# Reworked start of the attention prologue: relative-key load and transpose, split parameter semaphores, operand padding by DMA, and reordered early waits

A Trainium2 kernel in raw Bass, reviewed for correctness before it was run.

## The reference

~~~python
import numpy as np
import jax
import jax.numpy as jnp
def _softmax(x, axis=-1):
    return jax.nn.softmax(x, axis=axis)
def _gelu(x):
    return jax.nn.gelu(x, approximate=True)
def _silu(x):
    return jax.nn.silu(x)
def _sigmoid(x):
    return jax.nn.sigmoid(x)
def _layernorm(x, axis=-1, eps=1e-05):
    m = jnp.mean(x, axis=axis, keepdims=True)
    v = jnp.var(x, axis=axis, keepdims=True)
    return (x - m) / jnp.sqrt(v + eps)
def _scatter_add(tgt, idx, src, axis=0):
    return tgt.at[idx].add(src)
def _segment_sum(src, seg, n):
    return jax.ops.segment_sum(src, seg, n)
kernel_name = 'mk_sandwich_d1_jaxref_r8_26acef'
def setup_inputs(seed: int=0):
    np.random.seed(seed)
    _w = jnp.asarray
    def _L0_attn_setup():
        import jax, jax.numpy as jnp
        import numpy as np
        B, S, E, H, P = (2, 256, 128, 16, 256)
        HD = E // H
        key = jax.random.key(seed)
        ks = jax.random.split(key, 10)
        std = E ** (-0.5)
        x = jax.random.normal(ks[0], (B, S, E), jnp.float32)
        Wq = jax.random.normal(ks[1], (E, E), jnp.float32) * std
        Wk = jax.random.normal(ks[2], (E, E), jnp.float32) * std
        Wv = jax.random.normal(ks[3], (E, E), jnp.float32) * std
        Wo = jax.random.normal(ks[4], (E, E), jnp.float32) * std
        rel_key = jax.random.normal(ks[5], (P, HD), jnp.float32) * 0.02
        z = jnp.zeros((E,), jnp.float32)
        return {'x': x, 'Wq': Wq, 'bq': z, 'Wk': Wk, 'bk': z, 'Wv': Wv, 'bv': z, 'Wo': Wo, 'bo': z, 'rel_key': rel_key}
    _L0_attn_in = _L0_attn_setup()
    def _L0_ffn_setup():
        import jax, jax.numpy as jnp
        import numpy as np
        D_IN, D_HID = (128, 512)
        def _ternary(key, shape):
            return jax.random.randint(key, shape, -1, 2).astype(jnp.float32)
        def _tlin(x, w, s):
            return jnp.einsum('bsi,oi->bso', x, w) * s
        key = jax.random.key(seed)
        ks = jax.random.split(key, 12)
        inv = lambda fan: 1.0 / np.sqrt(fan).astype(np.float32)
        return {'x': jax.random.normal(ks[0], (4, 256, D_IN), dtype=jnp.float32), 'w1_w': _ternary(ks[1], (D_HID, D_IN)), 'w1_s': jax.random.uniform(ks[2], (D_HID,), dtype=jnp.float32) * inv(D_IN), 'w2_w': _ternary(ks[3], (D_HID, D_IN)), 'w2_s': jax.random.uniform(ks[4], (D_HID,), dtype=jnp.float32) * inv(D_IN), 'h1_w': _ternary(ks[5], (D_HID, D_HID)), 'h1_s': jax.random.uniform(ks[6], (D_HID,), dtype=jnp.float32) * inv(D_HID), 'h2_w': _ternary(ks[7], (D_HID, D_HID)), 'h2_s': jax.random.uniform(ks[8], (D_HID,), dtype=jnp.float32) * inv(D_HID), 'w3_w': _ternary(ks[9], (D_IN, D_HID)), 'w3_s': jax.random.uniform(ks[10], (D_IN,), dtype=jnp.float32) * inv(D_HID)}
    _L0_ffn_in = _L0_ffn_setup()
    _d = {'L0_attn_x': _L0_attn_in['x'], 'L0_attn_Wq': _L0_attn_in['Wq'], 'L0_attn_bq': _L0_attn_in['bq'], 'L0_attn_Wk': _L0_attn_in['Wk'], 'L0_attn_bk': _L0_attn_in['bk'], 'L0_attn_Wv': _L0_attn_in['Wv'], 'L0_attn_bv': _L0_attn_in['bv'], 'L0_attn_Wo': _L0_attn_in['Wo'], 'L0_attn_bo': _L0_attn_in['bo'], 'L0_attn_rel_key': _L0_attn_in['rel_key'], 'L0_ffn_w1_w': _L0_ffn_in['w1_w'], 'L0_ffn_w1_s': _L0_ffn_in['w1_s'], 'L0_ffn_w2_w': _L0_ffn_in['w2_w'], 'L0_ffn_w2_s': _L0_ffn_in['w2_s'], 'L0_ffn_h1_w': _L0_ffn_in['h1_w'], 'L0_ffn_h1_s': _L0_ffn_in['h1_s'], 'L0_ffn_h2_w': _L0_ffn_in['h2_w'], 'L0_ffn_h2_s': _L0_ffn_in['h2_s'], 'L0_ffn_w3_w': _L0_ffn_in['w3_w'], 'L0_ffn_w3_s': _L0_ffn_in['w3_s']}
    _x0 = _d['L0_attn_x']
    _d['L0_attn_x'] = jax.random.normal(jax.random.fold_in(jax.random.key(seed), 1), (4, 1024, 128), dtype=_x0.dtype)
    del _x0
    return _d
def reference(L0_attn_x, L0_attn_Wq, L0_attn_bq, L0_attn_Wk, L0_attn_bk, L0_attn_Wv, L0_attn_bv, L0_attn_Wo, L0_attn_bo, L0_attn_rel_key, L0_ffn_w1_w, L0_ffn_w1_s, L0_ffn_w2_w, L0_ffn_w2_s, L0_ffn_h1_w, L0_ffn_h1_s, L0_ffn_h2_w, L0_ffn_h2_s, L0_ffn_w3_w, L0_ffn_w3_s):
    def _L0_attn_ref(x, Wq, bq, Wk, bk, Wv, bv, Wo, bo, rel_key):
        import jax, jax.numpy as jnp
        import numpy as np
        B, S, E, H, P = (2, 256, 128, 16, 256)
        HD = E // H
        b, s, e = x.shape
        p, hd = rel_key.shape
        h = e // hd
        scale = hd ** (-0.5)
        def split_heads(t):
            return t.reshape(b, s, h, hd).transpose(0, 2, 1, 3)
        q = split_heads(x @ Wq + bq)
        k = split_heads(x @ Wk + bk)
        v = split_heads(x @ Wv + bv)
        scores = jnp.einsum('bhid,bhjd->bhij', q, k)
        rel = jnp.einsum('bhid,pd->bhip', q, rel_key)
        i = jnp.arange(s)[:, None]
        j = jnp.arange(s)[None, :]
        rel_idx = jnp.clip(j - i + p - 1, 0, p - 1)
        bias = jnp.take_along_axis(rel, jnp.broadcast_to(rel_idx[None, None], (b, h, s, s)), axis=3)
        causal = j <= i
        logits = jnp.where(causal[None, None], (scores + bias) * scale, -jnp.inf)
        attn = jax.nn.softmax(logits, axis=-1)
        out = jnp.einsum('bhij,bhjd->bhid', attn, v)
        out = out.transpose(0, 2, 1, 3).reshape(b, s, e)
        return out @ Wo + bo
    def _L0_ffn_ref(x, w1_w, w1_s, w2_w, w2_s, h1_w, h1_s, h2_w, h2_s, w3_w, w3_s):
        import jax, jax.numpy as jnp
        import numpy as np
        D_IN, D_HID = (128, 512)
        def _ternary(key, shape):
            return jax.random.randint(key, shape, -1, 2).astype(jnp.float32)
        def _tlin(x, w, s):
            return jnp.einsum('bsi,oi->bso', x, w) * s
        h = jax.nn.silu(_tlin(x, w1_w, w1_s)) * _tlin(x, w2_w, w2_s)
        h = jax.nn.gelu(_tlin(h, h1_w, h1_s), approximate=False)
        h = jax.nn.gelu(_tlin(h, h2_w, h2_s), approximate=False)
        return _tlin(h, w3_w, w3_s)
    x = L0_attn_x
    x = x + _layernorm(_L0_attn_ref(_layernorm(x, axis=-1), L0_attn_Wq, L0_attn_bq, L0_attn_Wk, L0_attn_bk, L0_attn_Wv, L0_attn_bv, L0_attn_Wo, L0_attn_bo, L0_attn_rel_key), axis=-1)
    x = x + _layernorm(_L0_ffn_ref(_layernorm(x, axis=-1), L0_ffn_w1_w, L0_ffn_w1_s, L0_ffn_w2_w, L0_ffn_w2_s, L0_ffn_h1_w, L0_ffn_h1_s, L0_ffn_h2_w, L0_ffn_h2_s, L0_ffn_w3_w, L0_ffn_w3_s), axis=-1)
    return x
_drawn_inputs = setup_inputs
def setup_inputs(seed=0):
    import zlib
    import numpy as np
    out = dict(_drawn_inputs(seed))
    spreads = {'L0_attn_bq': (0.0, 0.1),
     'L0_attn_bk': (0.0, 0.8),
     'L0_attn_bv': (0.0, 0.1),
     'L0_attn_bo': (0.0, 0.1)}
    factors = {'L0_attn_rel_key': 7.261}
    for name, (base, spread) in spreads.items():
        noise = np.random.default_rng([zlib.crc32(name.encode()), seed]).standard_normal(out[name].shape)
        drawn = base * np.exp(spread * noise) if base else spread * noise
        out[name] = jnp.asarray(drawn.astype(out[name].dtype))
    for name, factor in factors.items():
        out[name] = (out[name] * factor).astype(out[name].dtype)
    return out
~~~

## The kernel before

This version passed the check below.

Parts that the change does not touch are left out, as marked.

~~~python
import concourse.bass as bass
from concourse import mybir
from contextlib import ExitStack
F32 = mybir.dt.float32
F32R = mybir.dt.float32r
BF16 = mybir.dt.bfloat16
ALU = mybir.AluOpType
ACT = mybir.ActivationFunctionType
AX = mybir.AxisListType
B, S, E = 4, 1024, 128
HD, H = 8, 16
P = 256
HID = 512
TOK = B * S
BLK = 128
NB = S // BLK
HG = 4
UNITS = B * H // HG
PARTS = 3
ROWS = PARTS * PARTS * HD
KROWS = 96
EPS = 1e-5
SCALE = float(HD) ** -0.5
LIMIT = 60.0 / SCALE
GAP = 32
MASKED = -1.0e30
PIECES = [
# ... lines 28 to 37 left out
EVEN = 5
NG = len(PIECES)
FIRST = {(0, 4), (0, 5), (EVEN, 5), (EVEN + 1, 4)}
LAST = {(EVEN - 1, 4), (EVEN - 1, 5), (NG - 1, 2), (NG - 1, 3)}
PLAIN = (0, EVEN, EVEN + 1)
MOVED = {1: 0, 2: 2, 4: 4, NG - 1: 0}
FAR = [2 * i for i in range(8)]
NEAR = [2 * i + 3 for i in range(8)]
EVENW, ODDW = 16, 7
EVENB = 8 * EVENW + 2
TCOLS = 4 * BLK
SLOTS = 3
SCOLS = 2 * TCOLS
PBUFS = 4
UH = 2 * HG
NU = B * H // UH
HPS = HG // 2
STEPS = 2 * NG * HPS
ESTEPS = 2 * EVEN * HPS
SETS = 2 * NG
QB = UH * NB
RCH = SCOLS // QB
FILL = BLK // RCH
MCH = 2
MASKS = FILL // MCH
BG = H // HG
DROW = B * H * S
FC = 512
NC = S // FC
NT = FC // 128
NZ = 4
HC = HID // 128
# ... lines 70 to 76 left out
def turns(eng, n, body):
    body(0, True)
    with eng.Fori(1, n) as i:
        body(i, False)
def attention_ffn(nc, x, Wq, bq, Wk, bk, Wv, bv, Wo, bo, rel, w1, s1, w2, s2, h1, sh1, h2, sh2, w3, s3, out):
    with ExitStack() as ctx:
        ctx.enter_context(nc.allow_non_contiguous_dma(reason="small parameters"))
        build(nc, ctx, x, Wq, bq, Wk, bk, Wv, bv, Wo, bo, rel, w1, s1, w2, s2, h1, sh1, h2, sh2, w3, s3, out)
def build(nc, ctx, x, Wq, bq, Wk, bk, Wv, bv, Wo, bo, rel, w1, s1, w2, s2, h1, sh1, h2, sh2, w3, s3, out):
    def sb(name, shape, dt=F32, where=ctx):
        return where.enter_context(nc.sbuf_tensor(name, shape, dt))
    def ps(name, shape, where=ctx):
        return where.enter_context(nc.psum_tensor(name, shape, F32))
    def sem(name):
        return ctx.enter_context(nc.semaphore(name))
    q_dram = nc.dram_tensor("q_dram", [PARTS, HD, B * H, S], BF16, kind="Internal")
    qr_dram = nc.dram_tensor("qr_dram", [PARTS, HD, B * H, S], BF16, kind="Internal")
    k_dram = nc.dram_tensor("k_dram", [HD, PARTS, B * H, S], BF16, kind="Internal")
    m_dram = nc.dram_tensor("m_dram", [PARTS, B * H, S], BF16, kind="Internal")
    g_dram = nc.dram_tensor("g_dram", [HD, PARTS, P], BF16, kind="Internal")
    gx_dram = nc.dram_tensor("gx_dram", [HD, 3], F32, kind="Internal")
    r_dram = nc.dram_tensor("r_dram", [NB, BLK, 4 * BLK], F32, kind="Internal")
# ... lines 99 to 105 left out
    WEIGHTS = [("w1", w1, HC, E), ("w2", w2, HC, E), ("h1", h1, HC, HID), ("h2", h2, HC, HID), ("w3", w3, 1, HID)]
    EARLY = ()
# ... lines 108 to 113 left out
    operands = ExitStack()
    q_sb = [sb(f"q_sb{p}", [KROWS, HG * S], BF16, operands) for p in range(2)]
    q_rows = sb("q_rows", [ROWS, UH * S], BF16, operands)
    k_sb = [sb(f"k_sb{p}", [KROWS, HG * S], BF16, operands) for p in range(2)]
    v_sb = [sb(f"v_sb{p}", [128, NB, HG * 32], F32, operands) for p in range(2)]
    one = ExitStack()
    wq_sb, wk_sb, wv_sb = (sb(n, [128, 128], F32, one) for n in ("wq_sb", "wk_sb", "wv_sb"))
    bq_c, bk_c, r0_c, kb_c = (sb(n, [128, 1], F32, one) for n in ("bq_c", "bk_c", "r0_c", "kb_c"))
    bv_b = sb("bv_b", [128, NB, 128], F32, one)
    rel_t = sb("rel_t", [HD, P], F32, one)
    rel_s = sb("rel_s", [HD, P], F32, one)
    rel_r = sb("rel_r", [HD, P], F32, one)
    rel_p = sb("rel_p", [HD, PARTS, P], BF16, one)
    gx = sb("gx", [HD, 3], F32, one)
    g_ext = sb("g_ext", [128, 3], F32, one)
    hmask = sb("hmask", [128, 2 * GAP], F32, one)
    hneg = sb("hneg", [128, 2 * GAP], F32, one)
    own = sb("own", [128, S], F32, one)
    gap_max = sb("gap_max", [128, B], F32, one)
# ... lines 133 to 143 left out
    q_pos = sb("q_pos", [128, S], F32, one)
    k_ext = sb("k_ext", [128, 2], F32, one)
    k_sel = sb("k_sel", [128, 2, 2 * GAP], F32, one)
    m_neg, m_rest = (sb(n, [H, S], F32, one) for n in ("m_neg", "m_rest"))
    m_parts = sb("m_parts", [H, PARTS, S], BF16, one)
    pone = ExitStack()
    p_tr, p_q, p_k, p_v = (ps(n, [128, S], pone) for n in ("p_tr", "p_q", "p_k", "p_v"))
    s_alone = sem("s_alone")
    s_par = sem("s_par")
    s_gs = sem("s_gs")
    s_gst = sem("s_gst")
    s_gld = sem("s_gld")
    s_rw = sem("s_rw")
    s_pool = sem("s_pool")
    s_xin = sem("s_xin")
    s_ln = sem("s_ln")
    s_std = sem("s_std")
    s_xh = sem("s_xh")
    s_tr = sem("s_tr")
# ... lines 163 to 187 left out
    LNS = 5
    KX = 4
# ... lines 190 to 201 left out
    def load_q(u, hg):
        at = (u * 2 + hg) * (HG * S)
        sp.dma_start(q_sb[hg][0:ROWS, :], ap(q_dram, at,
                     [[DROW, PARTS * HD], [0, PARTS], [1, HG * S]])).then_inc(t_q[hg], 16)
        sp.dma_start(q_sb[hg][ROWS:ROWS + PARTS, :], ap(m_dram, at,
                     [[DROW, PARTS], [1, HG * S]])).then_inc(t_q[hg], 16)
    def load_k(u, hg):
        own = PARTS * HD
        for copy in range(PARTS):
            sp.dma_start(k_sb[hg][copy * own:(copy + 1) * own, :],
                         ap(k_dram, (u * 2 + hg) * (HG * S), [[DROW, own], [1, HG * S]])).then_inc(t_k[hg], 16)
    with nc.Block() as block:
        @block.sync
        def _(sp):
            def tokens(b):
                sp.dma_start(x_all[:, b * S:(b + 1) * S].rearrange("p (t e) -> p t e", e=E),
                             ap(x.tensor, b * (S * E), [[E, 128], [128 * E, NB], [1, E]])).then_inc(s_xin, 16)
            tokens(0)
            for dst, src in ((wq_sb[:, :], Wq), (wk_sb[:, :], Wk), (wv_sb[:, :], Wv),
                             (bq_c[:, :], bq.rearrange("(p a) -> p a", a=1)),
                             (bk_c[:, :], bk.rearrange("(p a) -> p a", a=1)),
                             (r0_c[:, :], ap(rel.tensor, 0, [[0, H], [1, HD], [1, 1]])),
                             (bv_b[:, :, :], ap(bv.tensor, 0, [[0, 128], [0, NB], [1, 128]])),
                             (rel_t[:, :], ap(rel.tensor, 0, [[1, HD], [HD, P]]))):
                sp.dma_start(dst, src).then_inc(s_par, 16)
            sp.wait_ge(s_xin, 16)
            tokens(1)
            sp.wait_ge(s_gs, 9)
            sp.dma_start(g_dram.ap(), rel_p[:, :, :]).then_inc(s_gst, 16)
            sp.dma_start(gx_dram.ap(), gx[:, :]).then_inc(s_gst, 16)
            sp.wait_ge(s_gst, 32)
            sp.dma_start(g_ext[:, :], ap(gx_dram, 0, [[0, H], [3, HD], [1, 3]])).then_inc(s_gld, 16)
            sp.wait_ge(s_pool, 3)
            sp.dma_start(rel_w[0:ROWS, 0:P], ap(g_dram, 0, [[0, PARTS], [P, HD * PARTS], [1, P]])).then_inc(s_rw, 16)
            sp.dma_start(rel_w[0:ROWS, P:P + BLK],
                         ap(g_dram, 0, [[0, PARTS], [P, HD * PARTS], [1, BLK]])).then_inc(s_rw, 16)
            for b in range(2, B):
                sp.wait_ge(s_xin, b * 16)
                tokens(b)
            sp.wait_ge(s_rw, 32)
            def shift(b):
                sp.wait_ge(s_mr, b * 2 + 2)
                sp.dma_start(ap(m_dram, b * (H * S), [[S, H], [DROW, PARTS], [1, S]]), m_parts[:, :, :]).then_inc(s_mst, 16)
            def batch(b, first, last):
                if last:
                    sp.wait_ge(s_pool, 16)
                    sp.wait_ge(s_qst, 16 * PARTS * b)
                    sp.wait_ge(s_kst, 16 * PARTS * b)
                    sp.wait_ge(s_mst, 16 * (b - 1))
                    sp.wait_ge(s_rst, 16 * PARTS * b)
                    sp.dma_start(q_rows[:, :], ap(qr_dram, 0, [[DROW, PARTS * HD], [0, PARTS], [1, UH * S]])).then_inc(t_qr[0], 16)
                    load_k(0, 0)
                    load_q(0, 0)
                if not first:
                    shift(b - 1)
                for part, made in enumerate((s_hi, s_mid, s_low)):
# ... lines 258 to 272 left out
        def _(pool):
            def step(ins, n):
                ins.then_inc(s_pool, 1)
                pool.wait_ge(s_pool, n)
            step(nc.gpsimd.memset(ident[:, :], 0.0), 1)
            step(nc.gpsimd.affine_select(out=ident[:, :], in_=ident[:, :], compare_op=ALU.not_equal, fill=1.0,
                                         base=0, pattern=[[-1, 128]], channel_multiplier=1), 2)
            step(nc.gpsimd.memset(rel_w[64:KROWS, :], 0.0), 3)
            step(nc.gpsimd.memset(hmask[:, :], 1.0), 4)
            step(nc.gpsimd.affine_select(out=hmask[:, :], in_=hmask[:, :], compare_op=ALU.is_ge, fill=0.0,
                                         base=0, pattern=[[0, 2], [-HD, GAP]], channel_multiplier=1), 5)
            step(nc.gpsimd.affine_select(out=hmask[:, :], in_=hmask[:, :], compare_op=ALU.is_ge, fill=0.0,
                                         base=HD - 1, pattern=[[0, 2], [HD, GAP]], channel_multiplier=-1), 6)
            step(nc.gpsimd.memset(hneg[:, :], 0.0), 7)
            step(nc.gpsimd.memset(gap_one[:, :], 0.0), 8)
            for p in range(2):
                step(nc.gpsimd.memset(q_sb[p][64:KROWS, :], 0.0), 9 + 4 * p)
                step(nc.gpsimd.memset(k_sb[p][64:KROWS, :], 1.0), 10 + 4 * p)
                pad = v_sb[p][:, :, :].rearrange("p n (h d) -> p n h d", h=HG)
                step(nc.gpsimd.memset(pad[:, :, :, HD:32], 0.0), 11 + 4 * p)
                step(nc.gpsimd.memset(pad[:, :, :, HD:HD + 1], 1.0), 12 + 4 * p)
            for b in range(B):
                for part, (made, n) in enumerate(((s_hi, b * 2 + 1), (s_mid, b * 2 + 1), (s_low, b * 2 + 1))):
                    pool.wait_ge(made, n)
                    if b > 0 and part == 0:
                        pool.wait_ge(s_rst, 16 * PARTS * b)
                    nc.gpsimd.tensor_copy(q_turned[:, part, :].rearrange("p (r i) -> p r i", i=NB),
                                          q_parts[:, part, :].rearrange("p (i r) -> p r i", i=NB)).then_inc(s_turned, 1)
        @block.vector
        def _(dve):
            def layernorm(b, first, meanwhile=None):
                tile = lambda t: x_all[:, b * S + t * E:b * S + (t + 1) * E] if isinstance(b, int) \
                    else x_all[:, bass.ds(b * S + t * E, E)]
                dve.wait_ge(s_xin, b * 16 + 16)
                for t in range(NB):
                    last = nc.vector.bn_stats(stats[:, t, :], tile(t))
# ... lines 309 to 313 left out
                dve.wait_ge(s_ln, b * LNS + 2)
                nc.vector.tensor_scalar(var_e[:, :], mv[:, :, 1], EPS, None, ALU.add).then_inc(s_ln, 1)
                if meanwhile:
                    meanwhile()
# ... lines 318 to 333 left out
            def shift_rest(b):
                dve.wait_ge(s_mhi, b * 2 + 1)
                nc.vector.tensor_tensor(m_rest[:, :], m_neg[:, :], m_parts[:, 0, :], ALU.subtract).then_inc(s_mr, 1)
            def shift_low(b):
                dve.wait_ge(s_mhi, b * 2 + 2)
                nc.vector.tensor_tensor(m_parts[:, 2, :], m_rest[:, :], m_parts[:, 1, :], ALU.subtract).then_inc(s_mr, 1)
            def batch(b, first, last_batch):
                if not last_batch:
                    layernorm(b + 1, False, None if first else lambda: gap(b - 1))
                elif not first:
                    gap(b - 1)
                if not first:
                    shift_rest(b - 1)
                dve.wait_ge(s_kf, b + 1)
                nc.vector.tensor_reduce(out=k_ext[:, 0:1], in_=kf[:, :], op=ALU.max, axis=AX.X).then_inc(s_kx, 1)
                nc.vector.tensor_reduce(out=k_ext[:, 1:2], in_=kf[:, :], op=ALU.min, axis=AX.X).then_inc(s_kx, 1)
                dve.wait_ge(s_kx, b * KX + 2)
                nc.vector.tensor_tensor(k_ext[:, :], k_ext[:, :], g_ext[:, 0:2], ALU.add).then_inc(s_kx, 1)
                dve.wait_ge(s_kx, b * KX + 3)
                nc.vector.tensor_tensor(k_ext[:, 0:1], k_ext[:, 0:1], k_ext[:, 1:2], ALU.subtract).then_inc(s_kx, 1)
                dve.wait_ge(s_kx, b * KX + 4)
                if not first:
                    dve.wait_ge(s_u, b * 2)
                for e in range(2):
                    last = nc.vector.tensor_scalar(k_sel[:, e, :], hmask[:, :], k_ext[:, e:e + 1], None, ALU.mult)
                last.then_inc(s_sel, 1)
                dve.wait_ge(s_qf, b + 1)
                nc.vector.scalar_tensor_tensor(out=own[:, :], in0=kf[:, :], scalar=g_ext[:, 2:3], in1=qf[:, :],
                                               op0=ALU.add, op1=ALU.mult).then_inc(s_own, 1)
                dve.wait_ge(s_hi, b * 2 + 1)
                nc.vector.tensor_tensor(q_rest[:, :], qf[:, :], q_parts[:, 0, :], ALU.subtract).then_inc(s_rest, 1)
                dve.wait_ge(s_hi, b * 2 + 2)
                nc.vector.tensor_tensor(k_rest[:, :], kf[:, :], k_parts[:, 0, :], ALU.subtract).then_inc(s_rest, 1)
                dve.wait_ge(s_v, b + 1)
                to = vo_all[:, b * (NB * 128):(b + 1) * (NB * 128)] if isinstance(b, int) \
                    else vo_all[:, bass.ds(b * (NB * 128), NB * 128)]
                nc.vector.tensor_tensor(to.rearrange("p (g n x) -> p g n x", g=BG, n=NB),
                                        p_v[:, :].rearrange("p (n g x) -> p g n x", n=NB, g=BG),
                                        bv_b[:, :, :].rearrange("p n (g x) -> p g n x", g=BG), ALU.add).then_inc(s_vst, 1)
                if not first:
                    shift_low(b - 1)
                dve.wait_ge(s_mid, b * 2 + 1)
                nc.vector.tensor_tensor(q_parts[:, 2, :], q_rest[:, :], q_parts[:, 1, :], ALU.subtract).then_inc(s_low, 1)
                dve.wait_ge(s_mid, b * 2 + 2)
                nc.vector.tensor_tensor(k_parts[:, 2, :], k_rest[:, :], k_parts[:, 1, :], ALU.subtract).then_inc(s_low, 1)
            layernorm(0, True)
            dve.wait_ge(s_par, 8 * 16)
            nc.vector.tensor_tensor(kb_c[:, :], bk_c[:, :], r0_c[:, :], ALU.add).then_inc(s_gs, 1)
            nc.vector.tensor_scalar(rel_s[:, :], rel_t[:, :], rel_t[:, 0:1], None, ALU.subtract).then_inc(s_gs, 1)
            dve.wait_ge(s_gs, 2)
            nc.vector.tensor_reduce(out=gx[:, 0:1], in_=rel_s[:, :], op=ALU.max, axis=AX.X).then_inc(s_gs, 1)
            nc.vector.tensor_reduce(out=gx[:, 1:2], in_=rel_s[:, :], op=ALU.min, axis=AX.X).then_inc(s_gs, 1)
            nc.vector.tensor_copy(rel_p[:, 0, :], rel_s[:, :]).then_inc(s_gs, 1)
            dve.wait_ge(s_gs, 5)
            nc.vector.tensor_tensor(rel_r[:, :], rel_s[:, :], rel_p[:, 0, :], ALU.subtract).then_inc(s_gs, 1)
            dve.wait_ge(s_gs, 6)
            nc.vector.tensor_copy(rel_p[:, 1, :], rel_r[:, :]).then_inc(s_gs, 1)
            dve.wait_ge(s_gs, 7)
            nc.vector.tensor_tensor(rel_p[:, 2, :], rel_r[:, :], rel_p[:, 1, :], ALU.subtract).then_inc(s_gs, 1)
            nc.vector.tensor_copy(gx[:, 2:3], rel_s[:, P - 1:P]).then_inc(s_gs, 1)
            dve.wait_ge(s_gld, 16)
            dve.wait_ge(s_pool, 8)
            nc.vector.tensor_scalar(hneg[:, GAP:GAP + H], hmask[:, GAP:GAP + H], -1.0, None, ALU.mult).then_inc(s_gs, 1)
            batches(dve, batch)
            gap(B - 1)
            shift_rest(B - 1)
            dve.wait_ge(s_gap, B)
            nc.vector.tensor_reduce(out=gap_one[GAP:GAP + H, :], in_=gap_max[GAP:GAP + H, :], op=ALU.max,
                                    axis=AX.X).then_inc(s_gap, 1)
            dve.wait_ge(s_gap, B + 1)
            nc.vector.tensor_scalar(gap_any[:, :], gap_one[:, :], LIMIT, None, ALU.is_gt).then_inc(s_gap, 1)
            shift_low(B - 1)
            dve.wait_ge(s_gsum, 1)
            nc.vector.tensor_reduce(out=far_flag[:, :], in_=p_tr[0:1, 0:128], op=ALU.max, axis=AX.X).then_inc(s_gap, 1)
        @block.scalar
        def _(act):
            def root(b):
                act.wait_ge(s_ln, b * LNS + 3)
                nc.scalar.activation(std[:, :], var_e[:, :], ACT.Sqrt).then_inc(s_std, 1)
            def transposed(b, first):
                if not first:
                    act.wait_ge(s_v, b)
                for j in range(2):
                    act.wait_ge(s_tr, b * 2 + j + 1)
                    nc.scalar.activation(xT[:, j * 512:(j + 1) * 512], p_tr[:, j * 512:(j + 1) * 512],
                                         ACT.Identity).then_inc(s_xT, 1)
            def shift_mid(b):
                act.wait_ge(s_mr, b * 2 + 1)
                nc.scalar.activation(m_parts[:, 1, :], m_rest[:, :], ACT.Identity).then_inc(s_mhi, 1)
            def batch(b, first, last_batch):
                if not last_batch:
                    root(b + 1)
                act.wait_ge(s_q, b + 1)
                if not first:
                    act.wait_ge(s_rest, b * 2)
                    act.wait_ge(s_u, b * 2)
                nc.scalar.activation(qf[:, :], p_q[:, :], ACT.Identity, bias=bq_c[:, 0:1]).then_inc(s_qf, 1)
                act.wait_ge(s_k, b + 1)
                nc.scalar.activation(kf[:, :], p_k[:, :], ACT.Identity, bias=kb_c[:, 0:1]).then_inc(s_kf, 1)
                if not last_batch:
                    transposed(b + 1, False)
                if not first:
                    act.wait_ge(s_turned, b * PARTS)
                    act.wait_ge(s_qst, b * (16 * PARTS))
                    act.wait_ge(s_kst, b * (16 * PARTS))
                act.wait_ge(s_qf, b + 1)
                nc.scalar.activation(q_parts[:, 0, :], qf[:, :], ACT.Identity).then_inc(s_hi, 1)
                act.wait_ge(s_kf, b + 1)
                nc.scalar.activation(k_parts[:, 0, :], kf[:, :], ACT.Identity).then_inc(s_hi, 1)
                nc.scalar.activation(q_pos[:, :], qf[:, :], ACT.Relu).then_inc(s_pos, 1)
                if not first:
                    shift_mid(b - 1)
                act.wait_ge(s_rest, b * 2 + 1)
# ... lines 447 to 450 left out
                    act.wait_ge(s_u, b * 2 + j + 1)
                    nc.scalar.activation(m_neg[:, j * 512:(j + 1) * 512], p_tr[0:H, j * 512:(j + 1) * 512],
                                         ACT.Identity, scale=-1.0).then_inc(s_mneg, 1)
                act.wait_ge(s_mneg, b * 2 + 2)
                if not first:
                    act.wait_ge(s_mst, b * 16)
                nc.scalar.activation(m_parts[:, 0, :], m_neg[:, :], ACT.Identity).then_inc(s_mhi, 1)
            root(0)
            transposed(0, True)
            act.wait_ge(s_par, 8 * 16)
            act.wait_ge(s_gs, 1)
            batches(act, batch)
            shift_mid(B - 1)
        @block.tensor
        def _(pe):
            pe.wait_ge(s_pool, 2)
            def transposes(b, first):
                pe.wait_ge(s_xh, b + 1)
                if isinstance(b, int) and b == 1:
                    pe.wait_ge(s_xT, 2)
                elif not first:
                    pe.wait_ge(s_mneg, b * 2 - 2)
                    pe.wait_ge(s_gap, b - 1)
# ... lines 474 to 493 left out
            def bound(b):
# ... lines 495 to 497 left out
                for j in range(2):
                    c = slice(j * 512, (j + 1) * 512)
                    nc.tensor.matmul(p_tr[0:2 * GAP, c], k_sel[:, 0, :], q_pos[:, c], start=True, stop=False)
                    nc.tensor.matmul(p_tr[0:2 * GAP, c], k_sel[:, 1, :], qf[:, c], start=False, stop=False)
                    nc.tensor.matmul(p_tr[0:2 * GAP, c], hneg[:, :], own[:, c], start=False, stop=True).then_inc(s_u, 1)
            def batch(b, first, last_batch):
                if not last_batch:
                    transposes(b + 1, False)
                    project_qk(b + 1, False)
                bound(b)
                if not last_batch:
                    project_v(b + 1, False)
            transposes(0, True)
            pe.wait_ge(s_par, 8 * 16)
            project_qk(0, True)
            project_v(0, True)
            pe.wait_ge(s_gs, 10)
            batches(pe, batch)
            pe.wait_ge(s_mneg, B * 2)
            pe.wait_ge(s_gap, B + 2)
            nc.tensor.matmul(p_tr[0:1, 0:128], gap_any[:, :], ident[:, :], start=True, stop=True).then_inc(s_gsum, 1)
    pone.close()
    one.close()
    largest_scores(nc, sem, ident, rel_w, far_flag, q_sb, q_dram, k_dram, m_dram, r_dram)
    two = ExitStack()
    even_b = sb("even_b", [128, EVENB * BLK], F32, two)
    odd_b = sb("odd_b", [128, UH * ODDW * BLK], F32, two)
    probs = [sb(f"probs{p}", [128, HG, TCOLS], F32, two) for p in range(PBUFS)]
    o_acc = sb("o_acc", [128, 2, S], F32, two)
    o_rcp = sb("o_rcp", [128, HG * NB], F32, two)
# ... lines 528 to 545 left out
    ODD_AT = {1: 0, 2: 1, 4: 2, 5: 3, 8: 4, 9: 5, 11: 6, 13: 7}
    EVEN_AT = {19: 0, 21: 1, 22: 2, 24: 3, 26: 4, 27: 5, 28: 6, 29: 7}
    DVE_ODD = {0: 0, 4: 2, 8: 4, 10: 6}
    DVE_EVEN = {19: 0, 22: 2, 24: 3, 28: 5, 31: 7}
    ACT_ODD = {1: 1, 4: 3, 8: 5, 12: 7}
    ACT_EVEN = {21: 1, 25: 4, 28: 6}
    PV_AT = [5, 7, 8, 9, 11, 14, 17, 18, 20, 21, 25, 26, 27, 28, 33, 34, 36, 37]
    KEEP_AT = {12: 0, 24: 1}
    SUM_AT = {30: 0, STEPS + 1: 1}
    TURN_AT = {30: 0, STEPS + 3: 1}
    NORM_AT = {32: 0, STEPS + 4: 1}
    LATEST = STEPS + 4
    def step(k):
        odd, k = (0, k) if k < ESTEPS else (1, k - ESTEPS)
        per = (NG - EVEN if odd else EVEN) * HPS
        hg, k = divmod(k, per)
        return odd * EVEN + k // HPS, hg, k % HPS
    BIASED = [g not in PLAIN for g in range(NG)]
# ... lines 564 to 578 left out
    SLOT_OF, BEFORE = {}, {}
# ... lines 580 to 586 left out
    CD, CA = {}, {}
# ... lines 588 to 590 left out
    REL = {e: at + 1 for at, e in enumerate(fills)}
# ... lines 592 to 615 left out
    with nc.Block() as block:
        @block.sync
        def _(sp):
# ... lines 619 to 622 left out
            for dst, src in [(wo_sb[:, :], Wo), (bo_b[:, :], ap(bo.tensor, 0, [[0, 128], [1, 128]])),
                             (s3_c[:, :], s3.rearrange("(p a) -> p a", a=1))] + \
                    [(d[:, :], ap(v.tensor, 0, [[1, 128], [128, HC]]))
                     for d, v in ((s1_c, s1), (s2_c, s2), (sh1_c, sh1), (sh2_c, sh2))]:
                sp.dma_start(dst, src).then_inc(a_small, 16)
            for u in range(1, NU):
                for half in range(2):
# ... lines 630 to 636 left out
        def _(pool):
# ... lines 638 to 649 left out
            def widen(u, hg):
# ... lines 651 to 653 left out
                nc.gpsimd.tensor_copy(v_sb[hg][:, :, :].rearrange("p n (h d) -> p n h d", h=HG)[:, :, :, 0:HD],
                                      vo_all[:, at:at + NB * 32].rearrange("p (n h d) -> p n h d", n=NB, h=HG)).then_inc(t_v, 1)
            for u in range(NU):
                for m in range(MASKS):
# ... lines 658 to 749 left out
        def _(dve):
# ... lines 751 to 754 left out
            def columns(slot, col, dims):
                return ap(p_s[slot], col * BLK, [[SCOLS, 128], [TCOLS, 2]] + dims)
            def add(u, k):
                g, hg, hp = step(k)
                h = hg * HG + hp * 2
# ... lines 760 to 795 left out
            def sum_up(u, hg):
                dve.wait_ge(t_pv, u * SETS + (2 * EVEN + (hg + 1) * (NG - EVEN)))
                nc.vector.tensor_tensor(o_acc[:, hg, BLK:S], o_acc[:, hg, BLK:S], p_o[:, BLK:S],
                                        ALU.add).then_inc(t_acc, 1)
            def normalise(u, hg):
                done = u * 2 + hg + 1
# ... lines 802 to 873 left out
def largest_scores(nc, sem, ident, rel_w, far_flag, q_sb, q_dram, k_dram, m_dram, r_dram):
    W = 4 * BLK
    got = ExitStack()
    q_h = got.enter_context(nc.sbuf_tensor("q_h", [ROWS, S], BF16))
    k_h = got.enter_context(nc.sbuf_tensor("k_h", [ROWS, S], BF16))
    terms = got.enter_context(nc.sbuf_tensor("terms", [BLK, NB, W], F32))
    skewed = got.enter_context(nc.sbuf_tensor("skewed", [BLK, NB, 3 * BLK], F32))
    neg_max = got.enter_context(nc.sbuf_tensor("neg_max", [BLK, NB], F32))
    rest = [got.enter_context(nc.sbuf_tensor(f"rest{i}", [NB, BLK], F32)) for i in range(PARTS - 1)]
    parts = got.enter_context(nc.sbuf_tensor("parts", [NB, PARTS, BLK], BF16))
    p_w = [got.enter_context(nc.psum_tensor(f"p_w{i}", [BLK, 2, W], F32)) for i in range(4)]
# ... lines 885 to 897 left out
    HEADS = B * H
    def taken(eng):
        return eng.value_load(far_flag[0:1, 0:1], min_val=0, max_val=1) > 0
    with nc.Block() as block:
        @block.sync
        def _(sp):
# ... lines 904 to 914 left out
            with sp.If(taken(sp)):
                sp.wait_ge(e_zero, 1)
                turns(sp, HEADS, head)
                sp.wait_ge(e_out, 16 * HEADS)
                sp.dma_start(q_sb[0][ROWS:ROWS + PARTS, :], ap(m_dram, 0, [[DROW, PARTS], [1, HG * S]])).then_inc(e_back, 16)
                sp.wait_ge(e_back, 16)
        @block.gpsimd
# ... lines 922 to 929 left out
        def _(pe):
            def head(g, first):
# ... lines 932 to 947 left out
                pe.wait_ge(e_max, g * (2 * NB) + 2 * NB)
                nc.tensor.transpose(p_w[0][0:NB, 0, 0:BLK], neg_max[:, :], ident[:, :]).then_inc(e_tr, 1)
            with pe.If(taken(pe)):
                turns(pe, HEADS, head)
        @block.vector
        def _(dve):
            def head(g, first):
# ... lines 955 to 961 left out
                for i in range(NB):
# ... lines 963 to 967 left out
                    nc.vector.tensor_tensor(tile[:, end - near * BLK:end], tile[:, end - near * BLK:end],
                                            skewed[:, i, (3 - near) * BLK:3 * BLK], ALU.add).then_inc(e_max, 1)
                    dve.wait_ge(e_max, step + 1)
                    nc.vector.tensor_reduce(out=neg_max[:, i:i + 1], in_=tile[:, 0:end], op=ALU.max, axis=AX.X,
                                            negate=True).then_inc(e_max, 1)
# ... lines 973 to 976 left out
                for part in range(PARTS):
                    nc.vector.tensor_copy(parts[:, part, :], source).then_inc(e_part, 1)
                    if part < PARTS - 1:
                        dve.wait_ge(e_part, g * 5 + 2 * part + 1)
                        nc.vector.tensor_tensor(rest[part][:, :], source, parts[:, part, :], ALU.subtract).then_inc(e_part, 1)
                        dve.wait_ge(e_part, g * 5 + 2 * part + 2)
                        source = rest[part][:, :]
# ... lines 984 to 987 left out
def stage3(nc, sb, ps, sem, ident, vo_all, x, out, WEIGHTS, EARLY, wnat, load_weight, a_wl, a_small, wo_sb, bo_b,
# ... lines 989 to 1037 left out
    PRE, POST = 14, 5
# ... lines 1039 to 1049 left out
    TILES = [t for lay in [(0, 0, 0), (0, 0, 1)] + [lay for n in range(B) for lay in layers(n)] for t in layer_tiles(*lay)]
    def ranks(kinds):
        return {t: i + 1 for i, t in enumerate(t for t in TILES if (t[1], t[1] == 0 and t[3]) in kinds)}
    Z = {t: i + 1 for i, t in enumerate(TILES)}
    SILU, GATE = (0, 0), (0, 1)
    HID = ((1, False), (2, False))
    ACTED = ranks((SILU,) + HID)
    GATED = ranks((GATE,))
    GHI = ranks(HID)
    OUTS = ranks(((3, False),))
# ... lines 1060 to 1085 left out
    with nc.Block() as block:
# ... lines 1087 to 1104 left out
        def _(pool):
            def gather(n):
                pool.wait_ge(r_otr, n * NC)
                nc.gpsimd.tensor_copy(o_cur[:, :, :].rearrange("p n (g d) -> p n g d", g=BG), heads_of(n)).then_inc(r_oc, 1)
            def add_x(n):
                pool.wait_ge(r_dv, n * PRE + 8)
                pool.wait_ge(r_x, n * 16 + 16)
                nc.gpsimd.tensor_tensor(x1_rows(n), x1_rows(n), y[:, :, :], ALU.add).then_inc(r_x1, 1)
            def add_x1(n):
                pool.wait_ge(w_dv, n * POST + POST)
                nc.gpsimd.tensor_tensor(res[:, :, :], res[:, :, :], x1_rows(n), ALU.add).then_inc(w_sum, 1)
            def split(n, k):
                for o in range(HC):
                    at = gate(n, k, o)
                    pool.wait_ge(f_mul, at)
                    if n > 0:
                        pool.wait_ge(f_z, Z[n - 1, 3, k, 4, 0])
                    nc.gpsimd.tensor_copy(hid_hi[k][0][:, o, :], act_f[k][:, o, :]).then_inc(f_hi, 1)
                    pool.wait_ge(f_hi, at)
                    nc.gpsimd.tensor_tensor(hid_lo[k][0][:, o, :], act_f[k][:, o, :], hid_hi[k][0][:, o, :].bitcast(F32),
                                            ALU.subtract).then_inc(f_lo0, 1)
            gather(1)
            add_x(0)
# ... lines 1128 to 1140 left out
        def _(pe):
            def weight_bank(i):
# ... lines 1143 to 1151 left out
                last.then_inc(a_w, 1)
            def transposes(dst, src, t0):
                for t in range(NT):
                    last = nc.tensor.transpose(dst[:, t * 128:(t + 1) * 128], src(t0 + t), ident[:, :])
# ... lines 1156 to 1234 left out
            pe.wait_ge(a_low, 2)
            nc.tensor.matmul(p_post[0][0:1, 0:128], low_any[:, :], ident[:, :], start=True, stop=True).then_inc(a_sum, 1)
            pe.wait_ge(a_low, 3)
            low = pe.value_load(low_flag[0:1, 0:1], min_val=0, max_val=1)
# ... lines 1239 to 1246 left out
        def _(act):
            def weight_bank(i):
                w, k, rows = wbanks[i]
                act.wait_ge(a_w, i + 1)
                nc.scalar.activation(whi[w][:, k, :], p_z[i % NZ][:, 0:rows * 128], ACT.Copy).then_inc(a_whi, 1)
            def low_sum(w):
                act.wait_ge(a_wlo, last_bank(w))
# ... lines 1254 to 1257 left out
            def pre_oT(n):
                if n > 0:
                    act.wait_ge(r_y, n * NC)
                for k in range(NC):
                    act.wait_ge(r_otr, n * NC + k + 1)
                    nc.scalar.activation(oT[:, k * FC:(k + 1) * FC], p_pre[k][:, :], ACT.Copy).then_inc(r_oT, 1)
            def pre_root(n, which):
                act.wait_ge(r_dv, n * PRE + (5, 11)[which])
                nc.scalar.activation(sd3[:, :], ve3[:, :], ACT.Sqrt).then_inc(r_sd, 1)
            def post_root(n):
# ... lines 1268 to 1307 left out
            LOW_AFTER = {4: 0, 5: 1, 8: 2}
# ... lines 1309 to 1347 left out
        def _(dve):
            def weight_bank(i):
                w, k, rows = wbanks[i]
                dve.wait_ge(a_whi, i + 1)
                nc.vector.tensor_tensor(wlo[w][:, k, :], p_z[i % NZ][:, 0:rows * 128],
                                        whi[w][:, k, :].bitcast(F32), ALU.subtract).then_inc(a_wlo, 1)
            def statistics(st, mv, ve, src, chain, at):
                for t in range(NB):
                    last = nc.vector.bn_stats(st[:, t, :], src(t))
# ... lines 1357 to 1361 left out
                dve.wait_ge(chain, at + 1)
                nc.vector.tensor_scalar(ve[:, :], mv[:, :, 1], EPS, None, ALU.add).then_inc(chain, 1)
            def normalised(n, which, src):
                at = n * PRE + 6 * (1 + which)
                dve.wait_ge(r_sd, n * 2 + which + 1)
                nc.vector.reciprocal(rs3[:, :], sd3[:, :]).then_inc(r_dv, 1)
                dve.wait_ge(r_dv, at)
# ... lines 1369 to 1375 left out
            def pre_y(n):
                if n > 0:
                    dve.wait_ge(r_xtr, n * NC)
                for k in range(NC):
                    dve.wait_ge(r_y, n * NC + k + 1)
                    nc.vector.tensor_tensor(y[:, k * NT:(k + 1) * NT, :], p_pre[k][:, :].rearrange("p (t e) -> p t e", e=E),
                                            bo_b[:, :].unsqueeze(1).broadcast_to([128, NT, 128]), ALU.add).then_inc(r_dv, 1)
                dve.wait_ge(r_dv, n * PRE + 2)
                statistics(st3, mv3, ve3, lambda t: y[:, t, :], r_dv, n * PRE + 3)
# ... lines 1385 to 1391 left out
            def pre_lo(n):
                for k in range(NC):
                    c = slice(k * FC, (k + 1) * FC)
                    dve.wait_ge(r_hi, n * NC + k + 1)
                    nc.vector.tensor_tensor(x1T_lo[:, c], p_pre[k][:, :], x1T_hi[:, c].bitcast(F32),
                                            ALU.subtract).then_inc(r_lo, 1)
            def post_statistics(n):
                dve.wait_ge(w_tr, n * NC + NC)
# ... lines 1400 to 1419 left out
            def splits(n, l, k):
                for o in range(HC):
                    tile = (n, l, k, l + 1, o)
                    dve.wait_ge(f_ghi, GHI[tile])
                    nc.vector.tensor_tensor(hid_lo[k][l % 2][:, o, :], act_f[k][:, o, :],
                                            hid_hi[k][l % 2][:, o, :].bitcast(F32), ALU.subtract).then_inc(f_lo, 1)
            dve.wait_ge(a_small, 7 * 16)
            weight_bank(0)
# ... lines 1428 to 1441 left out
            dve.wait_ge(a_lowa, len(WEIGHTS))
            nc.vector.tensor_scalar(low_max[:, :], low_max[:, :], 0.0, None, ALU.is_gt).then_inc(a_low, 1)
            dve.wait_ge(a_low, 1)
            nc.vector.tensor_reduce(out=low_any[:, :], in_=low_max[:, :], op=ALU.max, axis=AX.X).then_inc(a_low, 1)
# ... lines 1446 to 1472 left out
_INS = ['L0_attn_x', 'L0_attn_Wq', 'L0_attn_bq', 'L0_attn_Wk', 'L0_attn_bk', 'L0_attn_Wv', 'L0_attn_bv', 'L0_attn_Wo',
        'L0_attn_bo', 'L0_attn_rel_key', 'L0_ffn_w1_w', 'L0_ffn_w1_s', 'L0_ffn_w2_w', 'L0_ffn_w2_s', 'L0_ffn_h1_w',
        'L0_ffn_h1_s', 'L0_ffn_h2_w', 'L0_ffn_h2_s', 'L0_ffn_w3_w', 'L0_ffn_w3_s']
def kernel(**inputs):
# ... lines 1477 to 1482 left out
    for name in _INS:
        a = _np.ascontiguousarray(inputs[name])
        arrays[f"in_{name}_dram"] = a
        args.append(nc.dram_tensor(f"in_{name}_dram", a.shape, _mybir.dt.from_np(a.dtype), kind="ExternalInput").ap())
    args.append(nc.dram_tensor("out_dram", (B, S, E), _mybir.dt.float32, kind="ExternalOutput").ap())
# ... lines 1488 to 1491 left out
~~~

## The change

The prologue is shortened. The relative-key table is loaded in its natural row layout and transposed on the tensor engine into a corner of `p_v`, which replaces an element-by-element transposing load. The weights, the biases and the table get separate semaphores, and the waits on `g_ext` and the second square root move later. The padding rows of `q_sb` and `k_sb` are filled by DMA from a small `pads` tile instead of large Pool memsets, and the second batch of tokens is requested without holding up the sync queue.

~~~diff
--- before.py
+++ after.py
@@ -119,9 +119,10 @@
     one = ExitStack()
     wq_sb, wk_sb, wv_sb = (sb(n, [128, 128], F32, one) for n in ("wq_sb", "wk_sb", "wv_sb"))
     bq_c, bk_c, r0_c, kb_c = (sb(n, [128, 1], F32, one) for n in ("bq_c", "bk_c", "r0_c", "kb_c"))
     bv_b = sb("bv_b", [128, NB, 128], F32, one)
-    rel_t = sb("rel_t", [HD, P], F32, one)
+    rel_n = sb("rel_n", [128, P // 128, HD], F32, one)
+    pads = sb("pads", [128, 2, 512], BF16, one)
     rel_s = sb("rel_s", [HD, P], F32, one)
     rel_r = sb("rel_r", [HD, P], F32, one)
     rel_p = sb("rel_p", [HD, PARTS, P], BF16, one)
     gx = sb("gx", [HD, 3], F32, one)
@@ -149,8 +150,12 @@
     pone = ExitStack()
     p_tr, p_q, p_k, p_v = (ps(n, [128, S], pone) for n in ("p_tr", "p_q", "p_k", "p_v"))
     s_alone = sem("s_alone")
     s_par = sem("s_par")
+    s_wts = sem("s_wts")
+    s_relt = sem("s_relt")
+    s_pads = sem("s_pads")
+    s_gtr = sem("s_gtr")
     s_gs = sem("s_gs")
     s_gst = sem("s_gst")
     s_gld = sem("s_gld")
     s_rw = sem("s_rw")
@@ -216,16 +221,16 @@
             def tokens(b):
                 sp.dma_start(x_all[:, b * S:(b + 1) * S].rearrange("p (t e) -> p t e", e=E),
                              ap(x.tensor, b * (S * E), [[E, 128], [128 * E, NB], [1, E]])).then_inc(s_xin, 16)
             tokens(0)
-            for dst, src in ((wq_sb[:, :], Wq), (wk_sb[:, :], Wk), (wv_sb[:, :], Wv),
-                             (bq_c[:, :], bq.rearrange("(p a) -> p a", a=1)),
+            sp.dma_start(rel_n[:, :, :], ap(rel.tensor, 0, [[HD, 128], [128 * HD, P // 128], [1, HD]])).then_inc(s_relt, 16)
+            for dst, src in ((wq_sb[:, :], Wq), (wk_sb[:, :], Wk), (wv_sb[:, :], Wv)):
+                sp.dma_start(dst, src).then_inc(s_wts, 16)
+            for dst, src in ((bq_c[:, :], bq.rearrange("(p a) -> p a", a=1)),
                              (bk_c[:, :], bk.rearrange("(p a) -> p a", a=1)),
                              (r0_c[:, :], ap(rel.tensor, 0, [[0, H], [1, HD], [1, 1]])),
-                             (bv_b[:, :, :], ap(bv.tensor, 0, [[0, 128], [0, NB], [1, 128]])),
-                             (rel_t[:, :], ap(rel.tensor, 0, [[1, HD], [HD, P]]))):
+                             (bv_b[:, :, :], ap(bv.tensor, 0, [[0, 128], [0, NB], [1, 128]]))):
                 sp.dma_start(dst, src).then_inc(s_par, 16)
-            sp.wait_ge(s_xin, 16)
             tokens(1)
             sp.wait_ge(s_gs, 9)
             sp.dma_start(g_dram.ap(), rel_p[:, :, :]).then_inc(s_gst, 16)
             sp.dma_start(gx_dram.ap(), gx[:, :]).then_inc(s_gst, 16)
@@ -237,15 +242,21 @@
                          ap(g_dram, 0, [[0, PARTS], [P, HD * PARTS], [1, BLK]])).then_inc(s_rw, 16)
             for b in range(2, B):
                 sp.wait_ge(s_xin, b * 16)
                 tokens(b)
+            sp.wait_ge(s_pool, 9)
+            for p in range(2):
+                for rows, dst, which in ((ROWS + PARTS, q_sb[p], 0), (ROWS, k_sb[p], 1)):
+                    n = KROWS - rows
+                    sp.dma_start(ap(dst, rows * (HG * S), [[HG * S, n], [512, HG * S // 512], [1, 512]]),
+                                 ap(pads, which * 512, [[2 * 512, n], [0, HG * S // 512], [1, 512]])).then_inc(s_pads, 16)
+            sp.wait_ge(s_pads, 16 * 4)
             sp.wait_ge(s_rw, 32)
             def shift(b):
                 sp.wait_ge(s_mr, b * 2 + 2)
                 sp.dma_start(ap(m_dram, b * (H * S), [[S, H], [DROW, PARTS], [1, S]]), m_parts[:, :, :]).then_inc(s_mst, 16)
             def batch(b, first, last):
                 if last:
-                    sp.wait_ge(s_pool, 16)
                     sp.wait_ge(s_qst, 16 * PARTS * b)
                     sp.wait_ge(s_kst, 16 * PARTS * b)
                     sp.wait_ge(s_mst, 16 * (b - 1))
                     sp.wait_ge(s_rst, 16 * PARTS * b)
@@ -284,14 +295,14 @@
             step(nc.gpsimd.affine_select(out=hmask[:, :], in_=hmask[:, :], compare_op=ALU.is_ge, fill=0.0,
                                          base=HD - 1, pattern=[[0, 2], [HD, GAP]], channel_multiplier=-1), 6)
             step(nc.gpsimd.memset(hneg[:, :], 0.0), 7)
             step(nc.gpsimd.memset(gap_one[:, :], 0.0), 8)
+            nc.gpsimd.memset(pads[:, 0, :], 0.0)
+            step(nc.gpsimd.memset(pads[:, 1, :], 1.0), 9)
             for p in range(2):
-                step(nc.gpsimd.memset(q_sb[p][64:KROWS, :], 0.0), 9 + 4 * p)
-                step(nc.gpsimd.memset(k_sb[p][64:KROWS, :], 1.0), 10 + 4 * p)
                 pad = v_sb[p][:, :, :].rearrange("p n (h d) -> p n h d", h=HG)
-                step(nc.gpsimd.memset(pad[:, :, :, HD:32], 0.0), 11 + 4 * p)
-                step(nc.gpsimd.memset(pad[:, :, :, HD:HD + 1], 1.0), 12 + 4 * p)
+                step(nc.gpsimd.memset(pad[:, :, :, HD:32], 0.0), 10 + 2 * p)
+                step(nc.gpsimd.memset(pad[:, :, :, HD:HD + 1], 1.0), 11 + 2 * p)
             for b in range(B):
                 for part, (made, n) in enumerate(((s_hi, b * 2 + 1), (s_mid, b * 2 + 1), (s_low, b * 2 + 1))):
                     pool.wait_ge(made, n)
                     if b > 0 and part == 0:
@@ -347,8 +358,10 @@
                 dve.wait_ge(s_kf, b + 1)
                 nc.vector.tensor_reduce(out=k_ext[:, 0:1], in_=kf[:, :], op=ALU.max, axis=AX.X).then_inc(s_kx, 1)
                 nc.vector.tensor_reduce(out=k_ext[:, 1:2], in_=kf[:, :], op=ALU.min, axis=AX.X).then_inc(s_kx, 1)
                 dve.wait_ge(s_kx, b * KX + 2)
+                if first:
+                    dve.wait_ge(s_gld, 16)
                 nc.vector.tensor_tensor(k_ext[:, :], k_ext[:, :], g_ext[:, 0:2], ALU.add).then_inc(s_kx, 1)
                 dve.wait_ge(s_kx, b * KX + 3)
                 nc.vector.tensor_tensor(k_ext[:, 0:1], k_ext[:, 0:1], k_ext[:, 1:2], ALU.subtract).then_inc(s_kx, 1)
                 dve.wait_ge(s_kx, b * KX + 4)
@@ -376,11 +389,13 @@
                 nc.vector.tensor_tensor(q_parts[:, 2, :], q_rest[:, :], q_parts[:, 1, :], ALU.subtract).then_inc(s_low, 1)
                 dve.wait_ge(s_mid, b * 2 + 2)
                 nc.vector.tensor_tensor(k_parts[:, 2, :], k_rest[:, :], k_parts[:, 1, :], ALU.subtract).then_inc(s_low, 1)
             layernorm(0, True)
-            dve.wait_ge(s_par, 8 * 16)
-            nc.vector.tensor_tensor(kb_c[:, :], bk_c[:, :], r0_c[:, :], ALU.add).then_inc(s_gs, 1)
-            nc.vector.tensor_scalar(rel_s[:, :], rel_t[:, :], rel_t[:, 0:1], None, ALU.subtract).then_inc(s_gs, 1)
+            rel_t = p_v[0:HD, 0:P]
+            dve.wait_ge(s_gtr, 1)
+            nc.vector.tensor_copy(gx[:, 2:3], rel_t[:, 0:1]).then_inc(s_gs, 1)
+            dve.wait_ge(s_gs, 1)
+            nc.vector.tensor_scalar(rel_s[:, :], rel_t, gx[:, 2:3], None, ALU.subtract).then_inc(s_gs, 1)
             dve.wait_ge(s_gs, 2)
             nc.vector.tensor_reduce(out=gx[:, 0:1], in_=rel_s[:, :], op=ALU.max, axis=AX.X).then_inc(s_gs, 1)
             nc.vector.tensor_reduce(out=gx[:, 1:2], in_=rel_s[:, :], op=ALU.min, axis=AX.X).then_inc(s_gs, 1)
             nc.vector.tensor_copy(rel_p[:, 0, :], rel_s[:, :]).then_inc(s_gs, 1)
@@ -390,9 +405,10 @@
             nc.vector.tensor_copy(rel_p[:, 1, :], rel_r[:, :]).then_inc(s_gs, 1)
             dve.wait_ge(s_gs, 7)
             nc.vector.tensor_tensor(rel_p[:, 2, :], rel_r[:, :], rel_p[:, 1, :], ALU.subtract).then_inc(s_gs, 1)
             nc.vector.tensor_copy(gx[:, 2:3], rel_s[:, P - 1:P]).then_inc(s_gs, 1)
-            dve.wait_ge(s_gld, 16)
+            dve.wait_ge(s_par, 4 * 16)
+            nc.vector.tensor_tensor(kb_c[:, :], bk_c[:, :], r0_c[:, :], ALU.add).then_inc(s_gs, 1)
             dve.wait_ge(s_pool, 8)
             nc.vector.tensor_scalar(hneg[:, GAP:GAP + H], hmask[:, GAP:GAP + H], -1.0, None, ALU.mult).then_inc(s_gs, 1)
             batches(dve, batch)
             gap(B - 1)
@@ -420,17 +436,19 @@
             def shift_mid(b):
                 act.wait_ge(s_mr, b * 2 + 1)
                 nc.scalar.activation(m_parts[:, 1, :], m_rest[:, :], ACT.Identity).then_inc(s_mhi, 1)
             def batch(b, first, last_batch):
-                if not last_batch:
+                if not first and not last_batch:
                     root(b + 1)
                 act.wait_ge(s_q, b + 1)
                 if not first:
                     act.wait_ge(s_rest, b * 2)
                     act.wait_ge(s_u, b * 2)
                 nc.scalar.activation(qf[:, :], p_q[:, :], ACT.Identity, bias=bq_c[:, 0:1]).then_inc(s_qf, 1)
                 act.wait_ge(s_k, b + 1)
                 nc.scalar.activation(kf[:, :], p_k[:, :], ACT.Identity, bias=kb_c[:, 0:1]).then_inc(s_kf, 1)
+                if first:
+                    root(1)
                 if not last_batch:
                     transposed(b + 1, False)
                 if not first:
                     act.wait_ge(s_turned, b * PARTS)
@@ -456,10 +474,10 @@
                     act.wait_ge(s_mst, b * 16)
                 nc.scalar.activation(m_parts[:, 0, :], m_neg[:, :], ACT.Identity).then_inc(s_mhi, 1)
             root(0)
             transposed(0, True)
-            act.wait_ge(s_par, 8 * 16)
-            act.wait_ge(s_gs, 1)
+            act.wait_ge(s_par, 4 * 16)
+            act.wait_ge(s_gs, 10)
             batches(act, batch)
             shift_mid(B - 1)
         @block.tensor
         def _(pe):
@@ -506,13 +524,18 @@
                     project_qk(b + 1, False)
                 bound(b)
                 if not last_batch:
                     project_v(b + 1, False)
+            pe.wait_ge(s_relt, 16)
+            for x in range(P // 128):
+                last = nc.tensor.transpose(p_v[0:HD, x * 128:(x + 1) * 128], rel_n[:, x, :], ident[:, :])
+            last.then_inc(s_gtr, 1)
             transposes(0, True)
-            pe.wait_ge(s_par, 8 * 16)
+            pe.wait_ge(s_wts, 3 * 16)
             project_qk(0, True)
+            pe.wait_ge(s_gs, 2)
             project_v(0, True)
-            pe.wait_ge(s_gs, 10)
+            pe.wait_ge(s_gs, 11)
             batches(pe, batch)
             pe.wait_ge(s_mneg, B * 2)
             pe.wait_ge(s_gap, B + 2)
             nc.tensor.matmul(p_tr[0:1, 0:128], gap_any[:, :], ident[:, :], start=True, stop=True).then_inc(s_gsum, 1)
~~~

## The check

The check is the build for the chip, then a run in the instruction-level simulator with its race detector on. The run must end, and the outputs must be finite and agree with the reference within bounds. The ways it can end:

A. it passes
B. a data race: two accesses to the same memory (SBUF, PSUM or DRAM) that nothing orders, a PSUM bank conflict among them
C. a semaphore race: a wait that different increments can meet, or an increment or clear that is not ordered with a wait and can change what the wait sees
D. deadlock or hang: instructions wait on each other for ever, whether the build finds the cycle, the simulator stops, or the run times out
E. NaN or inf turns up in an output or on the way
F. wrong values: finite, but they differ from the reference by more than the check allows
G. a read of memory that was never written or still holds another tile's data, or an access out of bounds
H. the build refuses the kernel: no space, an operand or instruction that the hardware rules do not allow, or a check of the builder such as low-precision accumulation
I. the chip stops the program with an error

## The review, before the run

**Token loads and `s_xin` (least trusted).** The old code issued `tokens(0)`, then ran `sp.wait_ge(s_xin, 16)`, then issued `tokens(1)`. The loop for b = 2 and 3 keeps that form with `sp.wait_ge(s_xin, b * 16)`. The change deletes the wait before `tokens(1)`.

Nothing else on the sync queue between the two loads waits, because only `rel_n`, `r0_c`, weight and bias loads are issued there. Both 16-count loads on `s_xin` can therefore be in flight together.

The vector engine starts batch 0 with `dve.wait_ge(s_xin, b * 16 + 16)`, which is 16. Up to 32 increments are now available to meet it. Each load spans 128 partitions and so spreads over 16 DMA engines, each posting its own +1. Twelve from `tokens(0)` plus four from `tokens(1)` would pass the wait while part of batch 0 is still unwritten, and `bn_stats` reads it.

The Trainium skill's page "DMA: Bandwidth & Descriptors" describes this case. Two in-flight DMAs on one semaphore make an intermediate threshold unsafe, and sharing a queue does not order their completion. No line closes this suspicion. The batch-1 wait of 32 and the later waits of 48 and 64 remain exact totals.

**Other shared DMA semaphores.** These all wait for the full total:
- `s_wts`: 3 × 16, waited at 48.
- `s_par`: 4 × 16, waited at 64 by ACT and DVE.
- `s_relt`: one load, waited at 16.
- `s_pads`: 4 × 16, waited at 64.
- `s_gst`: 32.
- `s_rw`: 32.

**`s_gs`.** All increments come from DVE in order: 1 `gx` copy, 2 `rel_s`, 3–4 extremes, 5–8 parts and remainder, 9 final `gx[:, 2:3]`, 10 `kb_c`, 11 `hneg`. The sync engine waits 9, ACT 10, and PE 2 then 11. These match. `gx[:, 2:3]` is reused only after `dve.wait_ge(s_gs, 7)`, past its read at count 2.

**`p_v` reuse.** PE transposes into `p_v[0:HD, 0:256]`, inside one bank, and DVE reads after `s_gtr` reaches 1. `pe.wait_ge(s_gs, 2)` precedes `project_v(0, True)`, so both PSUM reads finish first. Meanwhile PE writes `p_tr`, `p_q` and `p_k`, which are other banks.

**Layout.** `rel_n[p, n, d]` holds row n·128+p, and its transpose gives `rel_t[d, n·128+p]`. This equals the old table. The fp32 transpose with `ident` from a `[128, 8]` input matches the existing `neg_max` transpose.

**Padding.** `ROWS` is 72 and `KROWS` is 96. The q fill covers rows 75–95 (21 rows) and the k fill rows 72–95 (24 rows). Each row is 8 × 512 = 4096 elements, the exact row width. The zero-step dimension is on the source only. The fills are disjoint from `load_q` and `load_k`.

Both `pads` memsets run on Pool, and only the second increments `s_pool` to 9. In-order completion covers the first. This is a minor doubt.

**`s_pool`.** Counts now end at 13. The old wait of 16 is removed, and the visible waits are 2, 3, 8 and 9. The `v_sb` pads are consumed in a later block.

**`g_ext`.** The `s_gld` wait moved to the first batch, before the first use in `k_ext`. The later `own` read is on the same engine.

**Deadlock.** In batch 0, ACT runs `qf` and `kf` before `root(1)`. Those need `project_qk(0)`, which depends on batch-0 transposes and weights, and also `s_par` at 64 and `s_gs` at 10. DVE's `layernorm(1)` waits on `root(1)`, but nothing before `root(1)` needs `layernorm(1)`. Sync reaches `s_gs` 9 without any batch work beyond the batch-0 layernorm. No cycle was found.

**Space and numerics.** Net SBUF growth is about 1 KiB per partition, and four semaphores are added. The subtraction of row 0 and the bf16 splitting are unchanged.

A 17%, B 8%, C 68%, D 2%, E 1%, F 1%, G 1%, H 2%, I 0%.
Forecast: C.

## The result

The version failed with a semaphore race.

~~~text
SemaphoreRace: SP (I-61) increments semaphore 117:s_xin from 16 to 32 and is not ordered after DVE (I-256)'s wait for it >= 16, which can be met by SP (I-52) (incremented it to 16) and also by this update: on hardware the wait may pass after either.
~~~

## The repair

A later version passed the same check. Against the failing version:

~~~diff
--- before.py
+++ after.py
@@ -224,18 +224,19 @@
             tokens(0)
             sp.dma_start(rel_n[:, :, :], ap(rel.tensor, 0, [[HD, 128], [128 * HD, P // 128], [1, HD]])).then_inc(s_relt, 16)
             for dst, src in ((wq_sb[:, :], Wq), (wk_sb[:, :], Wk), (wv_sb[:, :], Wv)):
                 sp.dma_start(dst, src).then_inc(s_wts, 16)
             for dst, src in ((bq_c[:, :], bq.rearrange("(p a) -> p a", a=1)),
                              (bk_c[:, :], bk.rearrange("(p a) -> p a", a=1)),
                              (r0_c[:, :], ap(rel.tensor, 0, [[0, H], [1, HD], [1, 1]])),
                              (bv_b[:, :, :], ap(bv.tensor, 0, [[0, 128], [0, NB], [1, 128]]))):
                 sp.dma_start(dst, src).then_inc(s_par, 16)
+            sp.wait_ge(s_xin, 16)
             tokens(1)
             sp.wait_ge(s_gs, 9)
             sp.dma_start(g_dram.ap(), rel_p[:, :, :]).then_inc(s_gst, 16)
             sp.dma_start(gx_dram.ap(), gx[:, :]).then_inc(s_gst, 16)
             sp.wait_ge(s_gst, 32)
             sp.dma_start(g_ext[:, :], ap(gx_dram, 0, [[0, H], [3, HD], [1, 3]])).then_inc(s_gld, 16)
             sp.wait_ge(s_pool, 3)
             sp.dma_start(rel_w[0:ROWS, 0:P], ap(g_dram, 0, [[0, PARTS], [P, HD * PARTS], [1, P]])).then_inc(s_rw, 16)
             sp.dma_start(rel_w[0:ROWS, P:P + BLK],
~~~

## Why

**The fault.** The change deleted `sp.wait_ge(s_xin, 16)` from in front of `tokens(1)`. After that, nothing on the sync queue stands between the two token loads except eight DMA issues: one for `rel_n`, three on `s_wts` and four on `s_par`. None of these waits on anything, and none increments `s_xin`.

Both token loads increment the same semaphore, through `.then_inc(s_xin, 16)`. The vector engine starts with `layernorm(0, True)`, whose first instruction is `dve.wait_ge(s_xin, b * 16 + 16)`. With b = 0 it waits for 16.

**How the message comes about.** The instruction numbers in the message agree with this reading. Suppose `tokens(0)` is I-52 and the queue's issues are numbered one after another. Then `rel_n` is 53, the weights are 54 to 56, the four loads on `s_par` are 57 to 60, and `tokens(1)` is 61.

The message says I-61 raises `s_xin` "from 16 to 32" and "is not ordered after DVE (I-256)'s wait for it >= 16". No semaphore makes SP wait for the DVE, or for the first load, before it issues I-61. The wait for 16 can therefore be met by the first load or helped along by the second: "on hardware the wait may pass after either".

**The arithmetic.** One batch is 1024 × 128 × 4 bytes = 512 KiB over 128 partitions, so each of 16 DMA engines carries 32 KiB. Each engine adds 1 to the semaphore when its share has landed. If four engines finish both loads while four others have finished neither, and the remaining eight have finished only the first, the count is 4 × 2 + 8 = 16. Four engines' shares of batch 0 are still missing, yet `bn_stats` may start reading `x_all`.

**The repair.** The only effective line is `sp.wait_ge(s_xin, 16)`, put back directly before `tokens(1)`. SP then issues the second load only when all 16 increments of the first have arrived. No increment of `tokens(1)` can stand in for a missing one of `tokens(0)`. By the time the count can exceed 16, batch 0 is in SBUF, so a DVE wait that passes late is harmless.

This is a cure and does more than quiet the checker. It is also the pattern that the loop for b = 2 and 3 kept throughout: `sp.wait_ge(s_xin, b * 16)` before `tokens(b)`. The wait now sits after the parameter loads, so `rel_n`, the weights and the biases are still issued beside batch 0.

**What is not involved.** The repair touches nothing else, and the repaired version passed the same check. The transposed `rel_n`, the reuse of `p_v`, the recount of `s_gs`, the `pads` DMAs, the moved `s_gld` wait and the moved `root(1)` therefore did not need changing.

Giving each batch its own semaphore should also remove the fault (not run).

**What stays open.** The run stopped at the race, so it does not show whether the outputs would have been wrong. It also does not show whether removing the wait would have saved any time.

## On a chip

It could do harm on a chip: `layernorm(0)` could read parts of batch 0 in `x_all` before they land, if some DMA engines finish both loads before others finish the first. This rests on the Trainium skill's page "DMA: Bandwidth & Descriptors", which reports stale partitions on trn2 in a test program where two DMAs in flight shared a semaphore. This kernel was not shown on a chip, and two loads in order with eight other DMAs between them may hide the effect in most runs.

## The review in hindsight

The review was right, and for the reason the tool gave. The deciding step was to take the deleted line seriously: "No line closes this suspicion." It checked that the issues between the two loads contain no wait, put b = 0 into `b * 16 + 16`, and compared 16 with the 32 increments now available. It then checked that six other DMA semaphores of the prologue are waited at their full totals, which set `s_xin` apart from them.

Its example of twelve increments plus four is sound. It left one condition unsaid. By the skill page's ordering rule, an engine's increment for `tokens(1)` lands after that engine's own writes for `tokens(0)`. An early pass therefore needs some engines to run a full share ahead of others. That narrows the window on a chip without closing it.

The places it called safe are consistent with the repair, which left all of them as they were and passed.

## What to carry to other kernels

When a change removes a wait between two DMAs that increment one semaphore, look for any wait on a partial total of that semaphore: a threshold of 16 is unsafe when a second load can add to the semaphore before the first has landed in full. Issue order on one queue does not replace that wait, because the engines finish independently. A wait for the full sum of all loads that can have incremented the semaphore by then, as on `s_par` and `s_wts` here, does not have this fault; otherwise hold back the next load until the earlier one has landed, or give each load in flight its own semaphore.
